# A change to a kernel

A Trainium2 kernel in raw Bass. Each change is traced through the code before it is run; then its result is given, and at the end why.

## The inputs

From the reference program:

~~~python
kernel_name = 'mk_conv_attn_hybrid_d2_conv_nhwc256_r4_432037'
~~~

The reference program's inputs, by name, type and shape:

~~~text
x: float32 [4, 16, 16, 64]
L0_conv_offset_w: float32 [3, 3, 64, 27]
L0_conv_offset_b: float32 [1, 1, 1, 27]
L0_conv_dcn_weight: float32 [64, 64, 3, 3]
L1_attn_w_qkv: float32 [768, 64]
L1_attn_w_out: float32 [64, 256]
L1_attn_b_out: float32 [64]
L1_attn_w1: float32 [256, 64]
L1_attn_wv: float32 [256, 64]
L1_attn_w2: float32 [64, 256]
L1_attn_ln1_g: float32 [64]
L1_attn_ln1_b: float32 [64]
L1_attn_ln2_g: float32 [64]
L1_attn_ln2_b: float32 [64]
L1_ffn_U_i: float32 [64, 64]
L1_ffn_V_i: float32 [64, 64]
L1_ffn_b_i: float32 [64]
L1_ffn_U_f: float32 [64, 64]
L1_ffn_V_f: float32 [64, 64]
L1_ffn_b_f: float32 [64]
L1_ffn_U_c: float32 [64, 64]
L1_ffn_V_c: float32 [64, 64]
L1_ffn_b_c: float32 [64]
L1_ffn_U_o: float32 [64, 64]
L1_ffn_V_o: float32 [64, 64]
L1_ffn_b_o: float32 [64]
~~~

## The kernel

This version passes the check below. Parts that the changes do not touch are left out, as marked.

~~~python
from contextlib import ExitStack
import numpy as np
import concourse.bass as bass
from concourse import mybir
F32 = mybir.dt.float32
BF16 = mybir.dt.bfloat16
ALU = mybir.AluOpType
ACT = mybir.ActivationFunctionType
AX = mybir.AxisListType
P = 128
B, SIDE, C = 4, 16, 64
N = SIDE * SIDE
TAPS = 9
OFFS = 3 * TAPS
OFFS2 = 2 * OFFS
ZC = TAPS * C // 2
HALVES = N // P
NHEADS, HD = 8, 32
HG = NHEADS * HD // P
HPG = NHEADS // HG
DFF = 256
FT = DFF // P
TT = 32
NT = N // TT
STEPS = TT
HC = C // 2
RING = 2 * STEPS
HATS_AT = 3
FIRST = EXP_TABLE = -3
QUERIES = -2
BLOCKS = (-2, -1, 0, 2)
HEADS = (12, 20)
GELU_TABLE = 19
PROJECT = 20
PROJECTED = 21
WIDEN = 22
GELU = 23
NARROW = 25
NARROWED = 26
STATS = (22, 26, 28)
AGGR = (23, 26, 28)
CENTRED = (24, 27)
SCALED = (24, 28, 29)
CELL_INPUT = 30
CELL_READY = 31
LEAD = 32
OUT_LAG = 1
GN_EPS = LN_EPS = 1e-5
COLS_LOAD = 4608
COLS_GROUPS = 4096
COLS_LN = 5632
COLS_TURN = 256
COLS_TURNED = 2048
NS_STEP = 820
NS_FILL = 54
NS_TABLE = 900
MOST = 3 * 512
COLS_EARLY = 512
NS_SCORES, NS_TURN, NS_WEIGH, NS_QUERIES = 535, 274, 290, 480
NS_PROJECT, NS_WIDEN, NS_NARROW, NS_INPUT, NS_PRELOAD, NS_STATES = 430, 545, 420, 140, 600, 210
K_ID, K_PAIR = 0, P
K_BASE = K_PAIR + P
K_GRID = K_BASE + HALVES * TAPS * 2
K_END = K_GRID + SIDE
CW_OW, CW_OB = 0, TAPS * OFFS2
CW_END = CW_OB + 1
AW_QKV, AW_OUT, AW_W1, AW_WV = 0, 768, 768 + HG * C, 768 + HG * C + DFF
AW_W2 = AW_WV + DFF
AW_BO = AW_W2 + FT * C
AW_END = AW_BO + 1
LW_V, LW_U, LW_END = 0, 3 * C, 6 * C
VEC_BO, VEC_G1, VEC_B1, VEC_G2, VEC_B2 = range(5)
def hybrid_kernel(nc, x_fm2, x_fm, conv_w, dcn_w, attn_w, lstm_w, vecs, consts, out):
    ctx = ExitStack()
    with ctx:
        def sb(name, shape, dt=F32):
            return ctx.enter_context(nc.sbuf_tensor(name, shape, dt))
        def bank(name):
            return ctx.enter_context(nc.psum_tensor(name, [P, 512], F32))
        def sem(name):
            return ctx.enter_context(nc.semaphore(name))
        X2 = sb("X2", [P, 2, N])
        X = sb("X", [C, B, N])
        CW = sb("CW", [P, CW_END])
        DW = sb("DW", [P, 2, TAPS * C])
        AW = sb("AW", [P, AW_END])
        LW = sb("LW", [C + 1, LW_END])
        VEC = sb("VEC", [P, 5, C])
        K = sb("K", [P, K_END])
# ... lines 90 to 93 left out
        OW = CW[:, CW_OW:CW_OB].rearrange("p (t o) -> p t o", t=TAPS)
        OB = CW[0:OFFS2, CW_OB:CW_OB + 1]
# ... lines 96 to 101 left out
        XN = sb("XN", [P, 2, SIDE + 2, SIDE + 2])
        XC = sb("XC", [P, 2, N])
        OM = sb("OM", [OFFS2, 2, N])
        POS = sb("POS", [P, 2, B, TAPS, HALVES])
        MK = sb("MK", [P, B, TAPS, HALVES])
        HAT = sb("HAT", [P, 2, B, TAPS, HALVES, SIDE])
        A = sb("A", [P, 4, HALVES, N])
        AT = sb("AT", [P, 4, 2, HALVES, P])
        Z = sb("Z", [P, 2, B, TAPS, C])
# ... lines 111 to 115 left out
        Y = sb("Y", [P, NT, C])
        YB = sb("YB", [P, NT, C])
        TB = sb("TB", [P, NT, C])
        YF = sb("YF", [P, B, N])
        KF = sb("KF", [P, HG, B, N])
        V = sb("V", [P, B, HALVES, NHEADS * HD])
        QB = sb("QB", [P, HG, B, HPG, TT])
        nmax = sb("nmax", [P, 2])
        rinv = sb("rinv", [P, 2])
        E = sb("E", [P, 2, N])
        ET = sb("ET", [P, 2, HALVES, P])
        O = sb("O", [P, HG, TT, B])
        AY = sb("AY", [P, P])
        R1 = sb("R1", [P, C])
        R2 = sb("R2", [P, C])
        X1 = sb("X1", [P, C])
        GE = sb("GE", [P, FT, P])
        FF = sb("FF", [P, FT, P])
        st = sb("st", [P, 3, 6])
        mv = sb("mv", [P, 3, 2])
        rs = sb("rs", [P, 3, 1])
        half_neg = sb("half_neg", [P, NT])
        T1 = sb("T1", [P, NT, C])
        LN3 = sb("LN3", [P, C])
        XT = sb("XT", [C + 1, NT, TT, B])
        VW = sb("VW", [P, 3, C])
        UW = sb("UW", [C + 1, 3, C])
        H = sb("H", [P, RING, B])
        SA = sb("SA", [C, 2, B, 3])
        TO = sb("TO", [C, B])
        OUT = sb("OUT", [P, 2, C])
        FB = sb("FB", [P, 512], BF16)
        banks = [bank(f"bank{i}") for i in range(8)]
        b_misc, b_om, b_omt = banks[0], banks[1], banks[2]
        b_z = banks[3:8] + banks[0:1]
        b_at = banks[1:4]
        b_cv = banks[4:6]
        b_t0 = (banks[0], banks[6])
        b_c0, b_c1, b_cs, b_s0, b_s1, b_et, b_pv, b_t = banks
        b_cell = [b_c0, b_c1]
        b_s = [b_s0, b_s1]
        b_v = [b_t, b_c0, b_c1, b_pv]
        rsum = [b_s[i][:, N:N + 1] for i in range(2)]
        CS = b_cs[C:P, 0:3 * B].rearrange("p (b q) -> p b q", q=3)
        TC = b_cs[C:P, 3 * B:4 * B]
        ld_x, ld_x1, ld_cw, ld_dw, ld_aw, ld_lw, ld_k, ld_v, zeroed, fb_zero, cs_zero = (sem(n) for n in (
            "ld_x", "ld_x1", "ld_cw", "ld_dw", "ld_aw", "ld_lw", "ld_k", "ld_v", "zeroed", "fb_zero", "cs_zero"))
        v_link = sem("v_link")
        p_link = sem("p_link")
        gn_sent, gn_avg, gn_var, gn_rs, xn_done, xc_done = (sem(n) for n in (
            "gn_sent", "gn_avg", "gn_var", "gn_rs", "xn_done", "xc_done"))
        om_mm, om_low, om_sb, omt_done, mask_act, dist, hat_abs, hat_act = (sem(n) for n in (
            "om_mm", "om_low", "om_sb", "omt_done", "mask_act", "dist", "hat_abs", "hat_act"))
        z_mm, z_sb, a_done, at_mm, at_sb, cv_mm, t0f_done = (sem(n) for n in (
            "z_mm", "z_sb", "a_done", "at_mm", "at_sb", "cv_mm", "t0f_done"))
        t0_mm, t0_sb, ln0_st, ln0_mv, ln0_rs, y_done, yt_mm, yf_done = (sem(n) for n in (
            "t0_mm", "t0_sb", "ln0_st", "ln0_mv", "ln0_rs", "y_done", "yt_mm", "yf_done"))
        k_mm, k_sb, v_mm, v_sb, yb_done = (sem(n) for n in ("k_mm", "k_sb", "v_mm", "v_sb", "yb_done"))
        q_mm, q_done, s_mm, s_max, e_done, e_inv, e_norm, et_mm, et_sb, pv_mm, o_done = (sem(n) for n in (
            "q_mm", "q_done", "s_mm", "s_max", "e_done", "e_inv", "e_norm", "et_mm", "et_sb", "pv_mm", "o_done"))
        yf_mm = sem("yf_mm")
        y_mm, r_done, ay_done, h_mm, ge_done, ff_done, ff_mm, t_mv, t_rs, t1_done, ln3_done, xt_mm, xt_done = (
            sem(n) for n in ("y_mm", "r_done", "ay_done", "h_mm", "ge_done", "ff_done", "ff_mm", "t_mv",
                             "t_rs", "t1_done", "ln3_done", "xt_mm", "xt_done"))
        centred, x1_done = sem("centred"), sem("x1_done")
        st_done = sem("st_done")
        tp_link = sem("tp_link")
        lw_done, ig_mm, o_mm, gates, o_gate, u_done, cell, tanh_c, h_done = (sem(n) for n in (
            "lw_done", "ig_mm", "o_mm", "gates", "o_gate", "u_done", "cell", "tanh_c", "h_done"))
        out_mm, out_add, stored = (sem(n) for n in ("out_mm", "out_add", "stored"))
        block = ctx.enter_context(nc.Block())
        GROUPS = [(b, k) for b in range(B) for k in range(TAPS)]
        UNITS = [(hg, b) for hg in range(HG) for b in range(B)]
        NU = len(UNITS)
        LAST = NT * STEPS
        def start(m):
            return m * STEPS - LEAD
        def at(g):
            return [(m, g - start(m)) for m in range(NT) if FIRST <= g - start(m) < LEAD]
        def leaving(g):
            m, o = divmod(g - OUT_LAG, STEPS)
            return m - 1 if o == 0 and 1 <= m <= NT else None
        VALUES_AT = (QUERIES, QUERIES + 1, 0, 1)
        VALUES_OUT_AT = (QUERIES, QUERIES + 1, 2, 3)
        SCORES_AT = [2 * u for u in range(NU)]
        EXP_AT = [2 * u + 1 for u in range(NU)]
        SUM_AT = [2 * u + 2 for u in range(NU)]
        TURN_AT = [2 * u + 3 for u in range(NU)]
        TURNED_AT = [2 * u + 4 for u in range(NU)]
        WEIGH_AT = [2 * u + 5 for u in range(NU)]
        EVERY = range(start(0) + FIRST, LAST + OUT_LAG + 2)
        def gate_out(m, gate, rows, cols):
            half, place = ((0, 0), (0, P), (C, 0))[gate]
            return b_cell[m % 2][half + rows.start:half + rows.stop, place + cols.start:place + cols.stop]
        @block.sync
        def _(sp):
            sp.dma_start(X2[:], x_fm2).then_inc(ld_x, 16)
            sp.dma_start(CW[:], conv_w).then_inc(ld_cw, 16)
            sp.dma_start(DW[:], dcn_w).then_inc(ld_dw, 16)
            sp.dma_start(AW[:], attn_w).then_inc(ld_aw, 16)
            sp.dma_start(VEC[:], vecs.rearrange("(o v) c -> o v c", o=1).to_broadcast([P, 5, C])).then_inc(ld_v, 16)
            for m in range(NT):
                sp.wait_ge(out_add, m + 1)
                if m >= 1:
                    sp.wait_ge(stored, 16 * m)
                sp.dma_start(out[m], OUT[:, m % 2, :]).then_inc(stored, 16)
            sp.wait_ge(stored, NT * 16)
        @block.gpsimd
        def _(pool):
            def link(ins, n=[0]):
                n[0] += 1
                ins.then_inc(p_link, 1)
                pool.wait_ge(p_link, n[0])
            nc.gpsimd.memset(XN[:], 0.0).then_inc(zeroed, 1)
            nc.gpsimd.memset(half_neg[:], -0.5).then_inc(zeroed, 1)
            nc.gpsimd.memset(H[:], 0.0).then_inc(zeroed, 1)
            nc.gpsimd.memset(VW[:], 0.0).then_inc(zeroed, 1)
            nc.gpsimd.memset(XT[:], 1.0).then_inc(zeroed, 1)
            nc.gpsimd.memset(SA[:], 1.0).then_inc(zeroed, 1)
            nc.gpsimd.memset(YF[:], 0.0).then_inc(zeroed, 1)
            nc.gpsimd.memset(AY[:], 0.0).then_inc(zeroed, 1)
            nc.gpsimd.memset(QB[:], 0.0).then_inc(zeroed, 1)
            pool.wait_ge(zeroed, 9)
            nc.gpsimd.memset(SA[:, 0, :, 0], 0.0).then_inc(zeroed, 1)
            pool.wait_ge(gn_var, 1)
            link(nc.gpsimd.tensor_scalar(gvar[:], gvar[:], GN_EPS, None, ALU.add))
            nc.gpsimd.tensor_tensor(grs[:, :, 0], gvar[:, :, 0], half_neg[:, 0:2], ALU.pow).then_inc(gn_rs, 1)
            pool.wait_ge(ld_lw, 16)
            for g, s in ((0, 0.5), (1, 1.0), (2, 0.5)):
                nc.gpsimd.tensor_scalar(VW[0:C, g, :], LW[0:C, LW_V + C * g:LW_V + C * (g + 1)], 0.5 * s, None,
                                        ALU.mult).then_inc(lw_done, 1)
                nc.gpsimd.tensor_scalar(UW[:, g, :], LW[:, LW_U + C * g:LW_U + C * (g + 1)], s, None,
                                        ALU.mult).then_inc(lw_done, 1)
            for i in range(2):
                half = slice(4 * i, 4 * i + 4)
                pool.wait_ge(ln0_mv, 4 * (i + 1))
                link(nc.gpsimd.tensor_scalar(rs0[:, half, 0], mv0[:, half, 1], LN_EPS, None, ALU.add))
                nc.gpsimd.tensor_tensor(rs0[:, half, 0], rs0[:, half, 0], half_neg[:, half], ALU.pow).then_inc(ln0_rs, 1)
            pool.wait_ge(ld_v, 16)
            pool.wait_ge(t0_sb, 2)
            nc.gpsimd.tensor_tensor(TB[:], T0[:], VEC[:, VEC_B2:VEC_B2 + 1, :].to_broadcast([P, NT, C]),
                                    ALU.add).then_inc(yb_done, 1)
            pool.wait_ge(y_done, NT)
            nc.gpsimd.tensor_tensor(YB[:], Y[:], VEC[:, VEC_BO:VEC_BO + 1, :].to_broadcast([P, NT, C]),
                                    ALU.add).then_inc(yb_done, 1)
            def inverse_root(m, j):
                i = 3 * m + j + 1
                pool.wait_ge(t_mv, i)
                nc.gpsimd.tensor_scalar(rs[:, j, :], mv[:, j, 1:2], LN_EPS, None, ALU.add).then_inc(tp_link, 1)
                pool.wait_ge(tp_link, i)
                nc.gpsimd.tensor_tensor(rs[:, j, :], rs[:, j, :], half_neg[:, 0:1], ALU.pow).then_inc(t_rs, 1)
            def normalised(m, u):
                i = NU * m + u
                pool.wait_ge(e_inv, i + 1)
                nc.gpsimd.tensor_scalar(E[:, i % 2, :], E[:, i % 2, :], rinv[:, i % 2:i % 2 + 1], 1.0, ALU.mult, ALU.mult
                                        ).then_inc(e_norm, 1)
            for g in EVERY:
                for m, o in at(g):
                    if m > 0 and o in SUM_AT:
                        normalised(m, SUM_AT.index(o))
                    if o in AGGR:
                        inverse_root(m, AGGR.index(o))
        @block.tensor
        def _(pe):
            def fill(cols, idle):
                while cols >= 128:
                    n = min(cols, 512)
                    nc.tensor.matmul(idle[:, 0:n], FB[:, 0:P], FB[:, 0:n], start=True, stop=True)
                    cols -= n
            pe.wait_ge(fb_zero, 1)
            fill(COLS_LOAD, banks[7])
            pe.wait_ge(ld_k, 16)
            pe.wait_ge(gn_sent, 2)
            nc.tensor.matmul(b_misc[:, 0:4], pair, gme[:].rearrange("p j s -> p (j s)"),
                             start=True, stop=True).then_inc(gn_avg, 1)
            fill(COLS_GROUPS, banks[7])
            pe.wait_ge(ld_cw, 16)
# ... lines 293 to 299 left out
            def z(i):
                b, pt = divmod(i, 2)
                if i >= 3:
                    pe.wait_ge(z_sb, 2 * (i - 2))
                for m in range(2):
                    nc.tensor.matmul(b_z[2 * (i % 3) + m][:, 0:ZC],
                                     XC[:, b // 2, P * pt:P * (pt + 1)], DW[:, b % 2, ZC * m:ZC * (m + 1)],
                                     start=True, stop=True).then_inc(z_mm, 1)
            pe.wait_ge(ld_dw, 16)
            pe.wait_ge(xc_done, 2)
# ... lines 310 to 319 left out
            def turn(g):
                pe.wait_ge(a_done, g + 1)
                if g == 0:
                    pe.wait_ge(dist, 1)
                if g >= 3:
                    pe.wait_ge(at_sb, g - 2)
                for pt in range(2):
                    for h in range(HALVES):
                        q = 2 * pt + h
                        mm = nc.tensor.transpose(b_at[g % 3][:, P * q:P * (q + 1)],
                                                 A[:, g % 4, h, P * pt:P * (pt + 1)], ident)
                mm.then_inc(at_mm, 1)
            def gather(g):
                b, k = GROUPS[g]
                pe.wait_ge(at_sb, g + 1)
                if g == 0:
                    pe.wait_ge(z_sb, 4 * B)
                if k == 0 and b >= 2:
                    pe.wait_ge(t0f_done, 2 * (b - 1))
                for pt in range(2):
                    mm = nc.tensor.matmul(b_cv[b % 2][C * pt:C * (pt + 1), 0:N], Z[:, pt, b, k, :],
                                          AT[:, g % 4, pt, :, :], start=(k == 0), stop=(k == TAPS - 1))
                mm.then_inc(cv_mm, 1)
# ... lines 343 to 361 left out
            pe.wait_ge(ld_aw, 16)
            pe.wait_ge(zeroed, 10)
            pe.wait_ge(yf_done, 2)
            for i in range(4):
                hg, m = divmod(i, 2)
                nc.tensor.matmul(banks[3 + i][:], AW[:, AW_QKV + 256 + P * hg:AW_QKV + 256 + P * (hg + 1)],
                                 YF[:, 2 * m:2 * m + 2, :], start=True, stop=True).then_inc(k_mm, 1)
            def values(b):
                if b == 3:
                    pe.wait_ge(k_sb, 4)
                for h in range(HALVES):
                    mm = nc.tensor.matmul(b_v[b][:, 256 * h:256 * (h + 1)], YF[:, b, P * h:P * (h + 1)],
                                          AW[:, AW_QKV + 512:AW_QKV + 768], start=True, stop=True)
                mm.then_inc(v_mm, 1)
            def queries(m):
                if m >= 1:
                    pe.wait_ge(et_sb, NU * m)
                else:
                    pe.wait_ge(k_sb, 3)
                for hg in range(HG):
                    mm = nc.tensor.matmul(b_et[:, P * hg:P * (hg + 1)], AW[:, AW_QKV + P * hg:AW_QKV + P * (hg + 1)],
                                          YF[:, :, TT * m:TT * (m + 1)], start=True, stop=True)
                mm.then_inc(q_mm, 1)
            def scores(m, u):
                hg, b = UNITS[u]
                i = NU * m + u
                if b == 0:
                    pe.wait_ge(q_done, NU * m + HPG * (hg + 1))
                if i >= 2:
                    pe.wait_ge(e_inv, i - 1)
                else:
                    pe.wait_ge(k_sb, 4)
                nc.tensor.matmul(b_s[i % 2][:, 0:N], QB[:, hg, b, :, :].rearrange("p h t -> p (h t)"), KF[:, hg, b, :],
                                 start=True, stop=True).then_inc(s_mm, 1)
            def turn_probs(m, u):
                i = NU * m + u
                if u == 0:
                    pe.wait_ge(q_done, NU * (m + 1))
                elif i >= 1:
                    pe.wait_ge(et_sb, i)
                pe.wait_ge(e_norm, i + 1)
                for h in range(HALVES):
                    mm = nc.tensor.transpose(b_et[:, P * h:P * (h + 1)], E[:, i % 2, P * h:P * (h + 1)], ident)
                mm.then_inc(et_mm, 1)
            def weigh(m, u):
# ... lines 407 to 409 left out
                if i < B:
                    pe.wait_ge(v_sb, B)
                if u == 0 and m >= 1:
                    pe.wait_ge(ff_done, m)
                if u == B:
                    pe.wait_ge(o_done, HG * m + 1)
                for half in range(HALVES):
                    for h in range(HPG):
                        r = slice(HD * h, HD * (h + 1))
                        c = slice(P * hg + HD * h, P * hg + HD * (h + 1))
                        mm = nc.tensor.matmul(b_pv[r, P * hg + TT * b:P * hg + TT * (b + 1)], V[:, b, half, c],
                                              ET[:, i % 2, half, TT * h:TT * (h + 1)], start=(half == 0),
                                              stop=(half == HALVES - 1), skip_group_check=True)
                mm.then_inc(pv_mm, 1)
            def project_turned(m):
                pe.wait_ge(o_done, HG * (m + 1))
                if m >= 1:
                    pe.wait_ge(xt_done, m)
                if m >= 2:
                    pe.wait_ge(out_add, m - 1)
                for hg in range(HG):
                    mm = nc.tensor.matmul(b_t[0:C, 0:P], AW[:, AW_OUT + C * hg:AW_OUT + C * (hg + 1)],
                                          O[:, hg, :, :].rearrange("p t b -> p (t b)"), start=(hg == 0), stop=(hg == HG - 1))
                mm.then_inc(yf_mm, 1)
            def project(m):
                for hg in range(HG):
                    mm = nc.tensor.matmul(b_pv[:, 0:C], O[:, hg, :, :].rearrange("p t b -> p (t b)"),
                                          AW[:, AW_OUT + C * hg:AW_OUT + C * (hg + 1)], start=(hg == 0), stop=(hg == HG - 1))
                mm.then_inc(y_mm, 1)
            def widen(m, part):
                dst = (b_t, b_pv)[part]
                if part == 0:
                    pe.wait_ge(ay_done, m + 1)
                else:
                    pe.wait_ge(r_done, 2 * m + 1)
                for j in range(FT):
                    w = AW_W1 + P * (FT * part + j)
                    mm = nc.tensor.matmul(dst[:, P * j:P * (j + 1)], AW[:, w:w + P], AY[:], start=True, stop=True)
                mm.then_inc(h_mm, 1)
            def narrow(m):
                pe.wait_ge(ff_done, m + 1)
                for j in range(FT):
                    mm = nc.tensor.matmul(b_t[:, 0:C], FF[:, j, :], AW[:, AW_W2 + C * j:AW_W2 + C * (j + 1)],
                                          start=(j == 0), stop=(j == FT - 1))
                mm.then_inc(ff_mm, 1)
            def turn_input(m):
                pe.wait_ge(ln3_done, m + 1)
                nc.tensor.transpose(b_t[0:C, 0:P], LN3[:], ident).then_inc(xt_mm, 1)
            def turn_states(m):
                pe.wait_ge(h_done, STEPS * (m + 1))
                pe.wait_ge(xt_done, min(m + 2, NT))
                r = slice(STEPS * (m % 2), STEPS * (m % 2) + STEPS)
                nc.tensor.transpose(b_t[:, 0:C], H[0:C, r, :].rearrange("p s b -> p (s b)"), ident[0:C, 0:C]
                                    ).then_inc(out_mm, 1)
            def preload(m):
                pe.wait_ge(xt_done, m + 1)
                if m >= 2:
                    pe.wait_ge(gates, STEPS * (m - 1))
                    pe.wait_ge(o_gate, STEPS * (m - 1))
                else:
                    pe.wait_ge(v_sb, B)
                    pe.wait_ge(lw_done, 6)
                    pe.wait_ge(zeroed, 10)
                for gate in range(3):
                    nc.tensor.matmul(gate_out(m, gate, slice(0, C), slice(0, P)), UW[:, gate, :],
                                     XT[:, m, :, :].rearrange("p s b -> p (s b)"), start=(gate != 1), stop=True,
                                     skip_group_check=True)
            def switched(g):
                return any(o in (EXP_TABLE + 1, GELU_TABLE + 1) for _, o in at(g))
            def planned(g):
                ns = 0
                for m, o in at(g):
                    ns += NS_QUERIES * (o == QUERIES) + NS_SCORES * (o in SCORES_AT) + NS_WEIGH * (o in WEIGH_AT)
                    ns += NS_TURN * (o in TURN_AT) + NS_PROJECT * (o in (PROJECT, PROJECTED))
                    ns += NS_WIDEN * (o in (WIDEN, WIDEN + 1)) + NS_NARROW * (o == NARROW)
                    ns += NS_INPUT * (o == CELL_INPUT) + NS_PRELOAD * (o == CELL_READY)
                return ns + NS_STATES * (leaving(g) is not None) - NS_TABLE * switched(g)
            def beside(g):
                for m, o in at(g):
                    if o == CELL_INPUT:
                        turn_input(m)
                    if o == CELL_READY:
                        preload(m)
                    if o == QUERIES:
                        queries(m)
                    if m == 0 and o in VALUES_AT:
                        values(VALUES_AT.index(o))
                    ahead = 2 if m == 0 else 0
# ... lines 498 to 509 left out
                    if o == WIDEN + 1:
                        widen(m, 1)
                    if o == NARROW:
                        narrow(m)
                if leaving(g) is not None:
                    turn_states(leaving(g))
            def gate_sums(m, s, gate):
                for r in (slice(0, HC), slice(HC, C)):
                    mm = nc.tensor.matmul(gate_out(m, gate, r, slice(B * s, B * (s + 1))), VW[0:C, gate, r],
                                          H[0:C, (STEPS * m + s - 1) % RING, :], start=False, stop=True,
                                          skip_group_check=True)
                return mm
            for g in EVERY:
                if 0 <= g < LAST:
                    m, s = divmod(g, STEPS)
                    if g >= 1:
                        pe.wait_ge(h_done, g)
                    gate_sums(m, s, 0)
                    gate_sums(m, s, 1).then_inc(ig_mm, 1)
                    idle = b_cell[(m + 1) % 2]
                    cols = P * ((NS_STEP - planned(g)) // NS_FILL)
                    if not switched(g):
                        cols = min(cols, MOST)
                    if g == LAST - 1:
                        cols = 0
                    gate_sums(m, s, 2).then_inc(o_mm, 1)
                    fill(cols, idle)
                elif start(0) + WEIGH_AT[0] < g < start(0) + CELL_READY:
                    fill(COLS_EARLY if g < start(0) + NARROWED else MOST, b_cell[1])
                beside(g)
        @block.scalar
        def _(act):
# ... lines 542 to 549 left out
            def z_out(i):
                b, pt = divmod(i, 2)
                for m in range(2):
                    act.wait_ge(z_mm, 2 * i + m + 1)
                    nc.scalar.copy(Z[:, pt, b, :, :].rearrange("p k f -> p (k f)")[:, ZC * m:ZC * (m + 1)],
                                   b_z[2 * (i % 3) + m][:, 0:ZC]).then_inc(z_sb, 1)
# ... lines 556 to 565 left out
            def hats_abs(b):
                v = HAT[:, :, b, :, :, :].rearrange("p d k h v -> p d (k h v)")
                act.wait_ge(dist, b + 1)
                nc.scalar.activation(v, v, ACT.Abs).then_inc(hat_abs, 1)
            def hats_relu(b):
                v = HAT[:, :, b, :, :, :].rearrange("p d k h v -> p d (k h v)")
                act.wait_ge(hat_abs, b + 1)
                nc.scalar.activation(v, v, ACT.Relu, bias=1.0, scale=-1.0).then_inc(hat_act, 1)
# ... lines 574 to 579 left out
            for g, (b, k) in enumerate(GROUPS):
                if k == HATS_AT and b + 1 < B:
                    hats_abs(b + 1)
                if k == HATS_AT + 2 and b + 1 < B:
                    hats_relu(b + 1)
                act.wait_ge(at_mm, g + 1)
                if g >= 4:
                    act.wait_ge(cv_mm, g - 3)
                nc.scalar.copy(AT[:, g % 4, :, :, :].rearrange("p a h q -> p (a h q)"), b_at[g % 3][:]
                               ).then_inc(at_sb, 1)
            act.wait_ge(zeroed, 10)
            act.wait_ge(t0_mm, 2)
            nc.scalar.copy(T0[:, 4:8, :].rearrange("p n c -> p (n c)"), b_t0[1][:, 0:4 * C]).then_inc(t0_sb, 1)
# ... lines 593 to 603 left out
            def blocks(m, part):
                act.wait_ge(q_mm, m + 1)
                if m >= 1:
                    act.wait_ge(s_mm, NU * m)
                hg = part // 2
                for h in range(2 * (part % 2), 2 * (part % 2) + 2):
                    r = slice(HD * h, HD * (h + 1))
                    nc.scalar.mul(QB[r, hg, :, h, :], b_et[r, P * hg:P * (hg + 1)].rearrange("p (b t) -> p b t", b=B),
                                  HD ** -0.5).then_inc(q_done, 1)
            def exponents(m, u):
                i = NU * m + u
                act.wait_ge(s_max, i + 1)
                if i >= 2:
                    act.wait_ge(et_mm, i - 1)
                nc.scalar.activation(E[:, i % 2, :], b_s[i % 2][:, 0:N], ACT.Exp, bias=nmax[:, i % 2:i % 2 + 1],
                                     accum_out=rsum[i % 2]).then_inc(e_done, 1)
            def turned(m, u):
                i = NU * m + u
                act.wait_ge(et_mm, i + 1)
                if i >= 2:
                    act.wait_ge(pv_mm, i - 1)
                nc.scalar.copy(ET[:, i % 2, :, :].rearrange("p h q -> p (h q)"), b_et[:, 0:N]).then_inc(et_sb, 1)
            def gelu(m):
                act.wait_ge(h_mm, 2 * m + 1)
                nc.scalar.activation(GE[:].rearrange("p j q -> p (j q)"), b_t[:, 0:FT * P], ACT.Gelu).then_inc(ge_done, 1)
            act.wait_ge(zeroed, 10)
            for g in EVERY:
                if 0 <= g < LAST:
                    m, s = divmod(g, STEPS)
                    act.wait_ge(ig_mm, g + 1)
                    nc.scalar.activation(SA[:, 0, :, 1:3].rearrange("p b g -> p g b"),
                                         b_cell[m % 2][0:C, 0:2 * P].rearrange("p (g s b) -> p g s b", g=2, b=B)[:, :, s, :],
                                         ACT.Tanh).then_inc(gates, 1)
                    act.wait_ge(o_mm, g + 1)
                    nc.scalar.activation(TO[:], gate_out(m, 2, slice(0, C), slice(B * s, B * (s + 1))), ACT.Tanh
                                         ).then_inc(o_gate, 1)
                    act.wait_ge(cell, g + 1)
                    nc.scalar.activation(TC, CS[:, :, 2], ACT.Tanh, scale=0.5).then_inc(tanh_c, 1)
                for m, o in at(g):
                    if o == EXP_TABLE:
                        nc.scalar.preload_act_table(ACT.Exp)
                    if o in BLOCKS:
                        blocks(m, BLOCKS.index(o))
                    if m == 0 and o in VALUES_OUT_AT[2:]:
                        b = VALUES_OUT_AT.index(o)
                        act.wait_ge(v_mm, b + 1)
                        nc.scalar.copy(V[:, b, :, :].rearrange("p h d -> p (h d)"), b_v[b][:]).then_inc(v_sb, 1)
# ... lines 651 to 659 left out
        def _(dve):
            def link(ins, n=[0]):
                n[0] += 1
                ins.then_inc(v_link, 1)
                dve.wait_ge(v_link, n[0])
# ... lines 665 to 673 left out
            link(nc.vector.tensor_tensor(gsq[:], gmv[:, :, 0:1], gmv[:, :, 0:1], ALU.mult))
            nc.vector.tensor_tensor(gme[:, :, 1:2], gsq[:], gmv[:, :, 1:2], ALU.add).then_inc(gn_sent, 1)
            dve.wait_ge(gn_avg, 1)
            link(nc.vector.tensor_copy(gmv[:].rearrange("p j s -> p (j s)"), b_misc[:, 0:4]))
            link(nc.vector.tensor_tensor(gsq[:], gmv[:, :, 0:1], gmv[:, :, 0:1], ALU.mult))
            nc.vector.tensor_tensor(gvar[:], gmv[:, :, 1:2], gsq[:], ALU.subtract).then_inc(gn_var, 1)
            dve.wait_ge(zeroed, 10)
            dve.wait_ge(gn_rs, 1)
            for j in range(2):
# ... lines 683 to 685 left out
            for j in range(2):
                dve.wait_ge(om_low, j + 1)
                nc.vector.tensor_tensor(OM[:, j, :], b_om[C:C + OFFS2, N * j:N * (j + 1)], OM[:, j, :], ALU.add
                                        ).then_inc(om_sb, 1)
            dve.wait_ge(ld_k, 16)
            dve.wait_ge(omt_done, 1)
            dve.wait_ge(mask_act, 4)
            for i in range(4):
# ... lines 694 to 696 left out
                for bb in range(2):
                    ins = nc.vector.tensor_tensor(POS[:, :, 2 * j + bb, :, h].rearrange("p d k -> p k d"),
                                                  src[:, bb], base[:, h], ALU.add)
            link(ins)
            pos = POS[:].rearrange("p d b k h -> p (d b k h)")
            nc.vector.tensor_scalar(MK[:], MK[:], 0.5, 0.5, ALU.mult, ALU.add)
            link(nc.vector.tensor_scalar(pos, pos, 0.0, float(SIDE + 1), ALU.max, ALU.min))
            def distances(b):
                kh = TAPS * HALVES
                p_b = POS[:, :, b, :, :].rearrange("p d k h -> p d (k h)")
                nc.vector.tensor_tensor(HAT[:, :, b, :, :, :].rearrange("p d k h v -> p d (k h) v"),
                                        p_b[:, :, :, None].to_broadcast([P, 2, kh, SIDE]),
                                        grid[:, None, None, :].to_broadcast([P, 2, kh, SIDE]),
                                        ALU.subtract).then_inc(dist, 1)
            def masked(b):
                dve.wait_ge(hat_act, b + 1)
                v = HAT[:, 0, b, :, :, :].rearrange("p k h v -> p (k h) v")
                m = MK[:, b, :, :].rearrange("p k h -> p (k h)")
                link(nc.vector.tensor_tensor(v, v, m[:, :, None].to_broadcast([P, TAPS * HALVES, SIDE]), ALU.mult))
            def sampled(b):
                dve.wait_ge(cv_mm, TAPS * (b + 1))
                if b == 0:
                    dve.wait_ge(ld_x1, 16)
                low, high = (b_cv[b % 2][C * i:C * (i + 1), 0:N].rearrange("p (n t) -> p n t", t=TT) for i in range(2))
                nc.vector.tensor_tensor(T0F[:, :, :, b], low, X[:, b, :].rearrange("p (n t) -> p n t", t=TT), ALU.add
                                        ).then_inc(t0f_done, 1)
                dve.wait_ge(t0f_done, 2 * b + 1)
                nc.vector.tensor_tensor(T0F[:, :, :, b], high, T0F[:, :, :, b], ALU.add).then_inc(t0f_done, 1)
            distances(0)
            distances(1)
            for g, (b, k) in enumerate(GROUPS):
# ... lines 728 to 734 left out
                nc.vector.tensor_tensor(A[:, g % 4, :, :].rearrange("p h (y x) -> p h y x", y=SIDE),
                                        HAT[:, 0, b, k, :, :, None].to_broadcast(sh),
                                        HAT[:, 1, b, k, :, None, :].to_broadcast(sh), ALU.mult).then_inc(a_done, 1)
                if k == 7 and b >= 1:
                    sampled(b - 1)
# ... lines 740 to 759 left out
            def values_out(b):
                dve.wait_ge(v_mm, b + 1)
                nc.vector.tensor_copy(V[:, b, :, :].rearrange("p h d -> p (h d)"), b_v[b][:]).then_inc(v_sb, 1)
            def largest(m, u):
                i = NU * m + u
                dve.wait_ge(s_mm, i + 1)
                nc.vector.tensor_reduce(nmax[:, i % 2:i % 2 + 1], b_s[i % 2][:, 0:N], AX.X, ALU.max, negate=True
                                        ).then_inc(s_max, 1)
            def inverse_sum(m, u):
                i = NU * m + u
                dve.wait_ge(e_done, i + 1)
                if i >= 2:
                    dve.wait_ge(e_norm, i - 1)
                nc.vector.reciprocal(rinv[:, i % 2:i % 2 + 1], rsum[i % 2]).then_inc(e_inv, 1)
            def normalised(m, u):
                i = NU * m + u
                dve.wait_ge(e_inv, i + 1)
                nc.vector.tensor_scalar(E[:, i % 2, :], E[:, i % 2, :], rinv[:, i % 2:i % 2 + 1], None, ALU.mult
                                        ).then_inc(e_norm, 1)
            def heads_out(m, hg):
                dve.wait_ge(pv_mm, NU * m + B * (hg + 1))
                if m >= 1:
                    dve.wait_ge(y_mm, m)
                nc.vector.tensor_copy(O[:, hg, :, :].rearrange("p t b -> p b t"),
                                      b_pv[:, P * hg:P * (hg + 1)].rearrange("p (b t) -> p b t", b=B)).then_inc(o_done, 1)
            def norm_stats(m, j, src):
                nc.vector.bn_stats(st[:, j, :], src).then_inc(st_done, 1)
            def norm_aggr(m, j):
                dve.wait_ge(st_done, 3 * m + j + 1)
                nc.vector.bn_aggr(mv[:, j, :], st[:, j, :]).then_inc(t_mv, 1)
            def norm_apply(m, j, dst, src):
                dve.wait_ge(t_rs, 3 * m + j + 1)
                return nc.vector.tensor_scalar(dst, src, mv[:, j, 0:1], rs[:, j, :], ALU.subtract, ALU.mult)
            def centre(m, j, r, gain):
                dve.wait_ge(t_mv, 3 * m + j + 1)
                nc.vector.scalar_tensor_tensor(out=r, in0=r, scalar=mv[:, j, 0:1], in1=VEC[:, gain, :],
                                               op0=ALU.subtract, op1=ALU.mult).then_inc(centred, 1)
            def scale(m, j, dst, r, bias):
                dve.wait_ge(centred, 2 * m + j + 1)
                dve.wait_ge(t_rs, 3 * m + j + 1)
                return nc.vector.scalar_tensor_tensor(out=dst, in0=r, scalar=rs[:, j, :], in1=bias,
                                                      op0=ALU.mult, op1=ALU.add)
            def beside_gates(g):
                for m, o in at(g):
                    if m == 0 and o in VALUES_OUT_AT[:2]:
                        values_out(VALUES_OUT_AT.index(o))
                    if m == 0 and o == VALUES_OUT_AT[-1] + 3:
                        dve.wait_ge(v_sb, B)
                        nc.vector.memset(CS, 0.0).then_inc(cs_zero, 1)
                    if o in EXP_AT:
                        largest(m, EXP_AT.index(o))
                    if o in HEADS:
                        heads_out(m, HEADS.index(o))
                    if o == PROJECTED:
                        dve.wait_ge(yf_mm, m + 1)
                        nc.vector.tensor_scalar(AY[0:C, :], b_t[0:C, 0:P], AW[0:C, AW_BO:AW_BO + 1], None, ALU.add
                                                ).then_inc(ay_done, 1)
                    if o == WIDEN:
                        dve.wait_ge(y_mm, m + 1)
                        nc.vector.tensor_tensor(R1[:], b_pv[:, 0:C], YB[:, m, :], ALU.add).then_inc(r_done, 1)
                    if o == AGGR[0]:
                        norm_aggr(m, 0)
                    if o == CENTRED[0]:
                        centre(m, 0, R1[:], VEC_G1)
                    if o == SCALED[0]:
                        scale(m, 0, X1[:], R1[:], VEC[:, VEC_B1, :]).then_inc(x1_done, 1)
                    if o == NARROW:
                        dve.wait_ge(ge_done, m + 1)
                        dve.wait_ge(h_mm, 2 * m + 2)
                        nc.vector.tensor_tensor(FF[:].rearrange("p j q -> p (j q)"), b_pv[:, 0:FT * P],
                                                GE[:].rearrange("p j q -> p (j q)"), ALU.mult).then_inc(ff_done, 1)
                    if o == NARROWED:
                        dve.wait_ge(ff_mm, m + 1)
                        dve.wait_ge(x1_done, m + 1)
                        nc.vector.tensor_tensor(R2[:], b_t[:, 0:C], X1[:], ALU.add).then_inc(r_done, 1)
                    if o == STATS[1]:
                        dve.wait_ge(r_done, 2 * m + 2)
                        norm_stats(m, 1, R2[:])
                    if o == CENTRED[1]:
                        centre(m, 1, R2[:], VEC_G2)
                    if o == SCALED[1]:
                        scale(m, 1, T1[:, m, :], R2[:], TB[:, m, :]).then_inc(t1_done, 1)
                    if o == STATS[2]:
                        dve.wait_ge(t1_done, m + 1)
                        norm_stats(m, 2, T1[:, m, :])
                    if o == CELL_READY:
                        dve.wait_ge(xt_mm, m + 1)
                        nc.vector.tensor_copy(XT[0:C, m, :, :].rearrange("p t b -> p (t b)"), b_t[0:C, 0:P]
                                              ).then_inc(xt_done, 1)
                if leaving(g - 1) is not None:
                    m = leaving(g - 1)
                    dve.wait_ge(out_mm, m + 1)
                    if m >= 2:
                        dve.wait_ge(stored, 16 * (m - 1))
                    nc.vector.scalar_tensor_tensor(out=OUT[:, m % 2, :], in0=b_t[:, 0:C], scalar=0.5, in1=T1[:, m, :],
                                                   op0=ALU.mult, op1=ALU.add).then_inc(out_add, 1)
            def beside_tanh(g):
                for m, o in at(g):
                    if o in SUM_AT:
                        inverse_sum(m, SUM_AT.index(o))
                        if m == 0:
                            normalised(m, SUM_AT.index(o))
                    if o == STATS[0]:
                        dve.wait_ge(r_done, 2 * m + 1)
                        norm_stats(m, 0, R1[:])
                    if o == AGGR[1]:
                        norm_aggr(m, 1)
                    if o == AGGR[2]:
                        norm_aggr(m, 2)
                    if o == SCALED[2]:
                        norm_apply(m, 2, LN3[:], T1[:, m, :]).then_inc(ln3_done, 1)
            for g in EVERY:
                cell_step = 0 <= g < LAST
                if cell_step:
                    if g >= 1:
                        dve.wait_ge(h_done, g)
                    else:
                        dve.wait_ge(cs_zero, 1)
                    nc.vector.scalar_tensor_tensor(out=SA[:, 1, :, 2], in0=H[0:C, (g - 1) % RING, :], scalar=0.5,
                                                   in1=CS[:, :, 2], op0=ALU.mult, op1=ALU.mult).then_inc(u_done, 1)
                beside_gates(g)
                if cell_step:
                    dve.wait_ge(gates, g + 1)
                    dve.wait_ge(u_done, g + 1)
                    nc.vector.tensor_tensor_scan(CS.rearrange("p b q -> p (b q)"),
                                                 SA[:, 0, :, :].rearrange("p b q -> p (b q)"),
                                                 SA[:, 1, :, :].rearrange("p b q -> p (b q)"), 0.0,
                                                 op0=ALU.mult, op1=ALU.add).then_inc(cell, 1)
                beside_tanh(g)
                if cell_step:
                    dve.wait_ge(tanh_c, g + 1)
                    dve.wait_ge(o_gate, g + 1)
                    if g % STEPS == 0 and g >= RING:
                        dve.wait_ge(out_mm, g // STEPS - 1)
                    nc.vector.scalar_tensor_tensor(out=H[0:C, g % RING, :], in0=TO[:], scalar=1.0, in1=TC,
                                                   op0=ALU.add, op1=ALU.mult).then_inc(h_done, 1)
def shape_constants():
    k = np.zeros((P, K_END), np.float32)
    p = np.arange(P)
    k[p, K_ID + p] = 1.0
    k[:, K_PAIR:K_PAIR + P] = np.where(p[:, None] // 2 == p[None, :] // 2, 0.5, 0.0)
    base = np.zeros((P, HALVES, TAPS, 2), np.float32)
    for h in range(HALVES):
# ... lines 903 to 906 left out
    k[:, K_GRID:K_GRID + SIDE] = np.arange(1, SIDE + 1)
    return k
def packed(i):
    f = {n: np.asarray(a) for n, a in i.items()}
# ... lines 911 to 940 left out
    a["consts"] = shape_constants()
    return a
def kernel(**inputs):
    import concourse.bacc as _bacc
    from concourse.bass_utils import run_bass_kernel_spmd as _run
    nc = _bacc.Bacc("TRN2", target_bir_lowering=False, num_devices=1)
    arrays = packed(inputs)
    args = [nc.dram_tensor(f"in_{n}", a.shape, F32, kind="ExternalInput").ap() for n, a in arrays.items()]
    out = nc.dram_tensor("out_0_dram", (NT, P, C), F32, kind="ExternalOutput").ap()
    hybrid_kernel(nc, *args, out)
    r = _run(nc, [{f"in_{n}": a for n, a in arrays.items()}], core_ids=[0])
    tiles = r.results[0]["out_0_dram"].reshape(NT, TT, B, C)
    return tiles.transpose(2, 0, 1, 3).reshape(B, SIDE, SIDE, C)
~~~

## The check

Each version is built for the chip and then run in the instruction-level simulator with its race detector on. The run must end, and the outputs must be finite and agree with the reference within bounds. A version can fail by a data race, a semaphore race, a deadlock, NaN or inf, wrong values, a read of memory that it has not written, or a refusal by the build. The simulator fills memory that was never written with NaN and refuses most reads of bytes that still belong to an earlier tile.

## Change 1, to the kernel above

~~~diff
--- before.py
+++ after.py
@@ -35,15 +35,15 @@
 PROJECTED = 21
 WIDEN = 22
 GELU = 23
-NARROW = 25
+NARROW = 24
 NARROWED = 26
-STATS = (22, 26, 28)
-AGGR = (23, 26, 28)
-CENTRED = (24, 27)
-SCALED = (24, 28, 29)
-CELL_INPUT = 30
-CELL_READY = 31
-LEAD = 32
+STATS = (22, 27, 29)
+AGGR = (23, 27, 30)
+CENTRED = (25, 28)
+SCALED = (26, 29, 31)
+CELL_INPUT = 31
+CELL_READY = 32
+LEAD = 33
 OUT_LAG = 1
 GN_EPS = LN_EPS = 1e-5
 COLS_LOAD = 4608
@@ -51,9 +51,9 @@
 COLS_LN = 5632
 COLS_TURN = 256
 COLS_TURNED = 2048
-NS_STEP = 820
+NS_STEP = 730
 NS_FILL = 54
-NS_TABLE = 900
+NS_TABLE = 620
 MOST = 3 * 512
 COLS_EARLY = 512
 NS_SCORES, NS_TURN, NS_WEIGH, NS_QUERIES = 535, 274, 290, 480
@@ -141,7 +141,7 @@
         VW = sb("VW", [P, 3, C])
         UW = sb("UW", [C + 1, 3, C])
         H = sb("H", [P, RING, B])
-        SA = sb("SA", [C, 2, B, 3])
+        IG = sb("IG", [P, B, 4])
         TO = sb("TO", [C, B])
         OUT = sb("OUT", [P, 2, C])
         FB = sb("FB", [P, 512], BF16)
@@ -156,8 +156,9 @@
         b_s = [b_s0, b_s1]
         b_v = [b_t, b_c0, b_c1, b_pv]
         rsum = [b_s[i][:, N:N + 1] for i in range(2)]
-        CS = b_cs[C:P, 0:3 * B].rearrange("p (b q) -> p b q", q=3)
-        TC = b_cs[C:P, 3 * B:4 * B]
+        CS = b_cs[C:P, 0:4 * B].rearrange("p (b q) -> p b q", q=4)
+        TC = b_cs[C:P, 4 * B:5 * B]
+        ig = IG[:].rearrange("p b q -> p (b q)")
         ld_x, ld_x1, ld_cw, ld_dw, ld_aw, ld_lw, ld_k, ld_v, zeroed, fb_zero, cs_zero = (sem(n) for n in (
             "ld_x", "ld_x1", "ld_cw", "ld_dw", "ld_aw", "ld_lw", "ld_k", "ld_v", "zeroed", "fb_zero", "cs_zero"))
         v_link = sem("v_link")
@@ -205,7 +206,7 @@
         WEIGH_AT = [2 * u + 5 for u in range(NU)]
         EVERY = range(start(0) + FIRST, LAST + OUT_LAG + 2)
         def gate_out(m, gate, rows, cols):
-            half, place = ((0, 0), (0, P), (C, 0))[gate]
+            half, place = ((0, 0), (C, 0), (0, P))[gate]
             return b_cell[m % 2][half + rows.start:half + rows.stop, place + cols.start:place + cols.stop]
         @block.sync
         def _(sp):
@@ -231,12 +232,11 @@
             nc.gpsimd.memset(H[:], 0.0).then_inc(zeroed, 1)
             nc.gpsimd.memset(VW[:], 0.0).then_inc(zeroed, 1)
             nc.gpsimd.memset(XT[:], 1.0).then_inc(zeroed, 1)
-            nc.gpsimd.memset(SA[:], 1.0).then_inc(zeroed, 1)
+            nc.gpsimd.memset(IG[:, :, 0:3], 0.0).then_inc(zeroed, 1)
+            nc.gpsimd.memset(IG[:, :, 3], 1.0).then_inc(zeroed, 1)
             nc.gpsimd.memset(YF[:], 0.0).then_inc(zeroed, 1)
             nc.gpsimd.memset(AY[:], 0.0).then_inc(zeroed, 1)
             nc.gpsimd.memset(QB[:], 0.0).then_inc(zeroed, 1)
-            pool.wait_ge(zeroed, 9)
-            nc.gpsimd.memset(SA[:, 0, :, 0], 0.0).then_inc(zeroed, 1)
             pool.wait_ge(gn_var, 1)
             link(nc.gpsimd.tensor_scalar(gvar[:], gvar[:], GN_EPS, None, ALU.add))
             nc.gpsimd.tensor_tensor(grs[:, :, 0], gvar[:, :, 0], half_neg[:, 0:2], ALU.pow).then_inc(gn_rs, 1)
@@ -472,7 +472,7 @@
                     pe.wait_ge(zeroed, 10)
                 for gate in range(3):
                     nc.tensor.matmul(gate_out(m, gate, slice(0, C), slice(0, P)), UW[:, gate, :],
-                                     XT[:, m, :, :].rearrange("p s b -> p (s b)"), start=(gate != 1), stop=True,
+                                     XT[:, m, :, :].rearrange("p s b -> p (s b)"), start=(gate != 2), stop=True,
                                      skip_group_check=True)
             def switched(g):
                 return any(o in (EXP_TABLE + 1, GELU_TABLE + 1) for _, o in at(g))
@@ -631,8 +631,8 @@
                 if 0 <= g < LAST:
                     m, s = divmod(g, STEPS)
                     act.wait_ge(ig_mm, g + 1)
-                    nc.scalar.activation(SA[:, 0, :, 1:3].rearrange("p b g -> p g b"),
-                                         b_cell[m % 2][0:C, 0:2 * P].rearrange("p (g s b) -> p g s b", g=2, b=B)[:, :, s, :],
+                    nc.scalar.activation(IG[:, :, 0:3:2],
+                                         b_cell[m % 2][:, B * s:B * (s + 1), None].to_broadcast([P, B, 2]),
                                          ACT.Tanh).then_inc(gates, 1)
                     act.wait_ge(o_mm, g + 1)
                     nc.scalar.activation(TO[:], gate_out(m, 2, slice(0, C), slice(B * s, B * (s + 1))), ACT.Tanh
@@ -828,20 +828,17 @@
                         dve.wait_ge(h_mm, 2 * m + 2)
                         nc.vector.tensor_tensor(FF[:].rearrange("p j q -> p (j q)"), b_pv[:, 0:FT * P],
                                                 GE[:].rearrange("p j q -> p (j q)"), ALU.mult).then_inc(ff_done, 1)
-                    if o == NARROWED:
-                        dve.wait_ge(ff_mm, m + 1)
-                        dve.wait_ge(x1_done, m + 1)
-                        nc.vector.tensor_tensor(R2[:], b_t[:, 0:C], X1[:], ALU.add).then_inc(r_done, 1)
                     if o == STATS[1]:
                         dve.wait_ge(r_done, 2 * m + 2)
                         norm_stats(m, 1, R2[:])
+                    if o == AGGR[2]:
+                        norm_aggr(m, 2)
                     if o == CENTRED[1]:
                         centre(m, 1, R2[:], VEC_G2)
                     if o == SCALED[1]:
                         scale(m, 1, T1[:, m, :], R2[:], TB[:, m, :]).then_inc(t1_done, 1)
-                    if o == STATS[2]:
-                        dve.wait_ge(t1_done, m + 1)
-                        norm_stats(m, 2, T1[:, m, :])
+                    if o == SCALED[2]:
+                        norm_apply(m, 2, LN3[:], T1[:, m, :]).then_inc(ln3_done, 1)
                     if o == CELL_READY:
                         dve.wait_ge(xt_mm, m + 1)
                         nc.vector.tensor_copy(XT[0:C, m, :, :].rearrange("p t b -> p (t b)"), b_t[0:C, 0:P]
@@ -864,10 +861,13 @@
                         norm_stats(m, 0, R1[:])
                     if o == AGGR[1]:
                         norm_aggr(m, 1)
-                    if o == AGGR[2]:
-                        norm_aggr(m, 2)
-                    if o == SCALED[2]:
-                        norm_apply(m, 2, LN3[:], T1[:, m, :]).then_inc(ln3_done, 1)
+                    if o == NARROWED:
+                        dve.wait_ge(ff_mm, m + 1)
+                        dve.wait_ge(x1_done, m + 1)
+                        nc.vector.tensor_tensor(R2[:], b_t[:, 0:C], X1[:], ALU.add).then_inc(r_done, 1)
+                    if o == STATS[2]:
+                        dve.wait_ge(t1_done, m + 1)
+                        norm_stats(m, 2, T1[:, m, :])
             for g in EVERY:
                 cell_step = 0 <= g < LAST
                 if cell_step:
@@ -875,15 +875,14 @@
                         dve.wait_ge(h_done, g)
                     else:
                         dve.wait_ge(cs_zero, 1)
-                    nc.vector.scalar_tensor_tensor(out=SA[:, 1, :, 2], in0=H[0:C, (g - 1) % RING, :], scalar=0.5,
+                    nc.vector.scalar_tensor_tensor(out=IG[C:P, :, 1], in0=H[0:C, (g - 1) % RING, :], scalar=0.5,
                                                    in1=CS[:, :, 2], op0=ALU.mult, op1=ALU.mult).then_inc(u_done, 1)
                 beside_gates(g)
                 if cell_step:
                     dve.wait_ge(gates, g + 1)
                     dve.wait_ge(u_done, g + 1)
-                    nc.vector.tensor_tensor_scan(CS.rearrange("p b q -> p (b q)"),
-                                                 SA[:, 0, :, :].rearrange("p b q -> p (b q)"),
-                                                 SA[:, 1, :, :].rearrange("p b q -> p (b q)"), 0.0,
+                    nc.vector.tensor_tensor_scan(CS.rearrange("p b q -> p (b q)")[:, 0:4 * B - 1],
+                                                 ig[0:C, 1:4 * B], ig[C:P, 0:4 * B - 1], 0.0,
                                                  op0=ALU.mult, op1=ALU.add).then_inc(cell, 1)
                 beside_tanh(g)
                 if cell_step:
~~~

### Trace

1. Hunks, in order.
 - Schedule constants: NARROW 25→24, later STATS, AGGR, CENTRED and SCALED offsets, CELL_INPUT 31, CELL_READY 32, LEAD 33.
 - NS_STEP and NS_TABLE: only the column count of `fill` changes.
 - `SA` [C,2,B,3] becomes `IG` [P,B,4] in SBUF.
 - `CS` becomes 16 columns and `TC` columns 16:20, both in PSUM `b_cs[C:P]`. The view `ig` is added.
 - `gate_out`: gate 1 moves to rows C:P column 0, gate 2 to rows 0:C column P, in `b_cell`.
 - Pool memsets: two for IG, with the SA pair and its wait removed. Semaphore `zeroed`.
 - `preload`: `start=(gate != 2)`.
 - ACT gates: reads 128 partitions of `b_cell`, writes IG columns 0 and 2, increments `gates`.
 - DVE: R2, stats 2, aggregate 2 and LN3 swap between `beside_gates` and `beside_tanh`.
 - DVE: `u` goes to `IG[C:P, :, 1]`. The scan reads `ig[0:C, 1:4*B]` and `ig[C:P, 0:4*B - 1]`.

2. Schedule. `start(m) = 32m - 33`.
 - CELL_READY falls at g = 32m-1, as before (32m-32+31). Tile 0 preloads at g = -1, tile 1 at 31, tile 7 at 223. Cell steps of tile m begin at 32m, so the preload precedes them.
 - `at(g)` admits o up to 32, so CELL_READY is reached. EVERY starts at -36.
 - Idle `fill` at g = 32m-1 is issued before `beside(g)`, on the same PE queue, so the preloaded bank is not overwritten later.

3. Does the normalisation chain still have every producer before its wait?
 - At o=24 DVE makes FF, with `h_mm` from PE at 23 and GELU at 23. PE `narrow` at 24 waits `ff_done`.
 - CENTRED[0] is 25 and SCALED[0] 26 in `beside_gates`. R2 comes at 26 in `beside_tanh`, so `x1_done` is ahead of its wait.
 - Stats 1 at 27 (gates part), aggregate 1 at 27 (tanh part), centre at 28, scale at 29. Stats 2 at 29 (tanh part) waits `t1_done`, issued earlier in that step.
 - Aggregate 2 at 30, LN3 at 31 in `beside_gates`. PE `turn_input` at 31 waits `ln3_done`, and DVE needs nothing from that PE call until o=32, where it waits `xt_mm`.
 - Pool's `inverse_root` runs at 23, 27, 30 in the order j=0,1,2, so `t_mv` and `tp_link` counts 3m+j+1 agree. No cycle appears. The unprinted part of `beside` is not judged.

4. `zeroed` count: XN, half_neg, H, VW, XT, two IG, YF, AY, QB make 10. All waits ask for 10. IG columns 0:3 and 3 are disjoint, so the two memsets need no order between them. Closed by the count.

5. Scan arithmetic. Output index 4b+q uses d0 = igL[4b+q+1] and d1 = igH[4b+q].
 - q=0: d0 = igL column 1 = 0, d1 = g, state g.
 - q=1: d0 = i, d1 = u, state i*g+u.
 - q=2: d0 = 1, d1 = g, state (1+i)g+u.
 - q=3: d0 = next batch's i, d1 = 1, finite, and the next q=0 multiplies by 0.
 - Old: 1, then i+1, then g(i+1)+u. The values agree, and `CS[:, :, 2]` still holds the cell. The last index, 14, is b=3 q=2. All three lengths are 15. `cs_zero` initialises all 16 CS columns.

6. Accumulation flags. Gate 0 (rows 0:C) clears that half of the bank and gate 1 (rows C:P) clears the other. Gate 2 in rows 0:C with start=False finds clear bits at columns P:2P and overwrites. Preload values are therefore right.

7. Are the scan's operands legal? Both tensor inputs are SBUF slices of one tensor: `ig[0:C, ...]` starts at partition 0 and `ig[C:P, ...]` at partition 64, which are quadrants 0 and 2.
 - The Trainium skill's VectorE page says the compiler back end compares the start partitions of the SBUF inputs of `tensor_tensor_scan`, among others, and refuses the instruction with NCC_IBIR297 when they differ.
 - Before the change both inputs were slices of `SA`, partitions 0:C, start 0. The output in PSUM at C:P is not an SBUF input.
 - The page's exemption concerns a pointer scalar in PSUM. The initial value here is the immediate 0.0, so the exemption does not apply.
 - The refusal needs no particular schedule: the instruction is emitted for each g in 0..255, identically.

8. Other DVE instructions with two inputs.
 - `u`: in0 is H in SBUF at 0, in1 is CS in PSUM, so there is one SBUF input. Output at C:P is only an output start.
 - H update: TO in SBUF at 0, TC in PSUM. Legal.
 - R2 reads `b_t` in PSUM and X1 in SBUF. Legal.
 Only the scan breaks the start-partition rule.

9. The ACT gate read and the PE write beside it.
 - PE: `gate_sums(m, s, 1).then_inc(ig_mm, 1)` then `gate_sums(m, s, 2).then_inc(o_mm, 1)`, with no wait between.
 - ACT: `act.wait_ge(ig_mm, g + 1)` then a read of `b_cell[m % 2][:, B*s:B*(s+1)]` on all 128 partitions.
 - At g=0: PE writes bank b_c0 rows 0:64, columns 128:132, while ACT may read rows 0:128, columns 0:4. At g=40 the same holds in b_c1, at g=255 in b_c1 again.
 - Nothing orders the pair. The skill's PSUM page says two engines on one bank × quadrant collide even at different columns. Previously gate 2 wrote rows C:P and ACT read rows 0:C, separate quadrants. This is a second fault, of kind B, met only once the kernel runs.

10. WAR on IG. ACT at step g+1 waits `ig_mm` g+2, after PE's `h_done` g+1, which follows the scan of g through `cell` and `tanh_c`. DVE's `u` also waits `h_done`. `u` and ACT write different columns. Closed.

11. Weighing. Arithmetic, counts and schedule hold. Two faults remain: the scan's SBUF inputs at partitions 0 and 64, certain and met at build, and the bank conflict between gate 2 and the gate read, met in the run. The build comes first, so the forecast is a refusal of the `tensor_tensor_scan` operands, with the PSUM conflict as the alternative if the build lets it through.

Verdict before the run: the build refuses it (chance of passing: 9 in 100).

### Result

The version failed with a data race.

~~~text
PsumBankConflict: PSUM bank conflict (core 0): Activation READ(bank0) and the earlier PE WRITE(bank0) both use PSUM bank 0, partitions 0-31, and nothing orders them: the earlier instruction is PE instruction #464 and engine Activation is only synchronized with PE instructions through #463.
Prior Instruction I-978 :  PE Matmult out=[dt.float32@bank0_set+128:[[512, 32], [1, 4]]] in=[dt.float32@H_set+252:[[256, 64], [1, 4]], dt.float32@VW_set+128:[[192, 64], [1, 32]]] start_tensor_calc=False stop_tensor_calc=True tile_size=(64, 32) tile_position=(0, 0) 
Current Instruction I-4612 : ACT Activation wait:S[ig_mm]>=1 out=[dt.float32@IG_set:[[16, 128], [2, 8]]] in=[dt.float32@bank0_set:[[512, 128], [1, 4], [0, 2]], 0, 1, 0] func=ActivationFunctionType.Tanh  update:S[gates]++1
~~~

## Trying a fix

Step 9 found this. I-978 is `gate_sums(m, s, 2)` at step 0, PE #464, writing partitions 0-31 at column 128; I-4612 is the gate read, whose `ig_mm` wait covers PE only through #463. The read has to wait for `o_mm`, as both gate 2 matmuls share its quadrants.

~~~diff
--- before.py
+++ after.py
@@ -632,8 +632,8 @@
                     m, s = divmod(g, STEPS)
                     act.wait_ge(ig_mm, g + 1)
+                    act.wait_ge(o_mm, g + 1)
                     nc.scalar.activation(IG[:, :, 0:3:2],
                                          b_cell[m % 2][:, B * s:B * (s + 1), None].to_broadcast([P, B, 2]),
                                          ACT.Tanh).then_inc(gates, 1)
-                    act.wait_ge(o_mm, g + 1)
                     nc.scalar.activation(TO[:], gate_out(m, 2, slice(0, C), slice(B * s, B * (s + 1))), ACT.Tanh
                                          ).then_inc(o_gate, 1)
~~~

`o_mm` rises on the last gate 2 matmul, issued with no wait after gate 1, so no cycle arises. The next sums wait for `h_done`, which follows both gate reads, and `fill` uses the other bank. Counts stay g + 1. The run got past the build despite the scan's start partitions. A later fault in the shifted schedule or the interleaved `IG` writes could still show, but the printed orders hold. Chance of passing: 82 in 100.

The patched version passed the check.

The run confirms that holding the gate read until `o_mm` removes the reported conflict and that no other shows in this check; the patched version was not run on a chip. It cures the fault and keeps the `IG` layout. It gives up the overlap of the gate read with gate 2's sums, and the `ig_mm` wait is now redundant. Gate 2 in a bank other than the gate pair's could keep the overlap, but all eight banks already have users, so its accesses would have to be ordered against those of them that share its quadrants.

## Why change 1 failed

Disjoint columns do not help: the Trainium skill's PSUM page sets the rule per bank and 32-partition quadrant. Before the change gate 2 wrote rows C:P while ACT read rows 0:C, so the late `o_mm` wait, placed after the gate read, was enough. A chip is exposed too: by that page, overlapping accesses raise `PSUM_COLLISION` and a colliding read mostly returns wrong data (not run).

The trace in hindsight. Step 9 holds. Step 7 and the ranking in step 11 went wrong. Step 7 took `ig[0:C, 1:4*B], ig[C:P, 0:4*B - 1]` at partitions 0 and 64 as a refusal certain at build, and step 11 put it first.

The results contradict that: the failing version reached the simulator, and the patched version passes with this scan. The VectorE page does say that the compiler back end refuses such inputs with NCC_IBIR297, so page and check disagree. Step 7 assumed that this check's build applies that refusal, which no printed line shows. By that page such a scan can hang a chip only together with a later Vector instruction that reads a shared quadrant through the second read interface, with no wait on the scan between them. Between the scan and the wait for `tanh_c`, which follows `cell`, the printed cell steps have no instruction with two SBUF tensor inputs and none of a kind that the page lists with a 2-port mode; whether `bn_stats` and `bn_aggr` have one is not shown (not run).

Step 9's fault could have been ranked as certain from the printed code: gate 2 is issued after the `ig_mm` increment at every cell step, and in the failing version ACT waits for `o_mm` only after the gate read.

To carry over. When an activation is widened to more PSUM partitions, or an accumulator moves within a bank, compare each read's quadrants with every matmul into the same bank that is issued after the increment that the read waits on and is not itself held until the read is done, even at disjoint columns. In this check, do not rank a compiler refusal known only from a page above an unordered bank access that the code shows.
